# A change to a kernel

A Trainium2 kernel in Tile. Each change is traced through the code before it is run; then its result is given, and at the end why.

## The inputs

The reference program's inputs, by name, type and shape:

~~~text
x: float32 [8, 512, 512]
itok_B_0_15: int32 [8]
itok_B_34_63: int32 [8]
fside_Bx16xSxS_0: float32 [8, 16, 512, 512]
itok_B_0_7: int32 [8]
condB_dt: float32 [8]
mask_Bx1xSxS_bk0: bool [8, 1, 512, 512]
L0_cond_down_W: float32 [128, 512]
L0_cond_down_b: float32 [128]
L0_cond_up_W: float32 [512, 128]
L0_cond_up_b: float32 [512]
L0_cond_expert_W: float32 [16, 128, 128]
L0_cond_expert_b: float32 [16, 128]
L0_cond_domain_emb: float32 [16, 128]
L0_cond_ln_gamma: float32 [512]
L0_cond_ln_beta: float32 [512]
L1_cond_W_ada: float32 [512, 1024]
L1_cond_b_ada: float32 [1024]
L1_cond_Wq: float32 [512, 512]
L1_cond_bq: float32 [512]
L1_cond_Wk: float32 [512, 512]
L1_cond_bk: float32 [512]
L1_cond_Wv: float32 [512, 512]
L1_cond_bv: float32 [512]
L1_cond_Wo: float32 [512, 512]
L1_cond_bo: float32 [512]
L1_cond_W1: float32 [512, 2048]
L1_cond_b1: float32 [2048]
L1_cond_W2: float32 [2048, 512]
L1_cond_b2: float32 [512]
L1_cond_g2: float32 [512]
L1_cond_beta2: float32 [512]
L2_cond_Wi: float32 [8, 512, 2048]
L2_cond_bi: float32 [8, 2048]
L2_cond_Wo: float32 [8, 2048, 512]
L2_cond_bo: float32 [8, 512]
L2_cond_gamma: float32 [8, 512]
L2_cond_beta: float32 [8, 512]
L3_cond_A_grid: float32 [2, 512, 512]
L3_cond_B_grid: float32 [3, 512, 512]
~~~

## The kernel

This version passes the check below.

~~~python
import math
from contextlib import ExitStack
from itertools import chain
import numpy as np
import concourse.bass as bass
import concourse.tile as tile
from concourse import mybir
from concourse.bass import ds
from concourse.masks import make_identity
from concourse._compat import with_exitstack
F32 = mybir.dt.float32
BF = mybir.dt.bfloat16
FR = mybir.dt.float32r
I32 = mybir.dt.int32
U8 = mybir.dt.uint8
AF = mybir.ActivationFunctionType
ALU = mybir.AluOpType
PSUM = bass.MemoryType.PSUM
DRAM = bass.MemoryType.DRAM
P = 128
S = 512
D = 512
KC = D // P
H = 16
HD = 32
A = 128
NE0 = 16
NE2 = 8
FF = 2048
NF = FF // P
MASKED = -1.0e30
ORDER = mybir.DependencyInfo(mybir.DependencyClass.NoSync, mybir.DependencyReason.DATA)
JW = P + 2
EV = 4
LAG = 2
BEHIND = 2
AHEAD = 3
BACKS = {1: (0,), 2: (1,), 3: (2,), 5: (3,), 6: (4,)}
LO1, LO2 = "vv", "gg"
def run(main, *others):
    for n, _ in enumerate(main):
        for start, every, g in others:
            if n >= start and (n - start) % every == 0:
                next(g, None)
    for _, _, g in others:
        for _ in g:
            pass
class K:
    def __init__(self, tc, ins, outs, nb):
        self.tc, self.nc, self.i, self.o, self.nb = tc, tc.nc, ins, outs, nb
    def split(self, hi, lo, src, hi_eng="v", lo_eng="v"):
        nc = self.nc
        if hi_eng == "v":
            nc.vector.tensor_copy(hi, src)
        else:
            nc.scalar.activation(hi, src, AF.Copy)
        eng = nc.vector if lo_eng == "v" else nc.gpsimd
        return eng.tensor_tensor(lo, src, hi.bitcast(F32), ALU.subtract)
    def mm3(self, ps, terms, start=True, stop=True):
        n = len(terms)
        for t, (lh, ll, rh, rl) in enumerate(terms):
            mm = self.nc.tensor.matmul
            mm(ps, lh, rh, start=start and t == 0, stop=False)
            mm(ps, lh, rl, start=False, stop=False)
            mm(ps, ll, rh, start=False, stop=stop and t == n - 1)
    def setup(self, cp):
        nc, tc, i, nb = self.nc, self.tc, self.i, self.nb
        self.ident = cp.tile([P, P], F32, name="ident")
        make_identity(nc, self.ident)
        self.mhalf = cp.tile([P, KC], F32, name="mhalf")
        nc.gpsimd.memset(self.mhalf, -0.5)
        self.cols = cp.tile([P, i["cols"].shape[1]], F32, name="cols")
        nc.sync.dma_start(self.cols, i["cols"])
        c = self.cols
        self.c_downb, self.c_bada = c[:, 0:1], c[:, 1:9]
        self.c_bq, self.c_bk, self.c_bv, self.c_bo = c[:, 9:13], c[:, 13:17], c[:, 17:21], c[:, 21:25]
        self.c_b1, self.c_b2, self.c_g2, self.c_beta2 = c[:, 25:41], c[:, 41:45], c[:, 45:49], c[:, 49:53]
        ti = cp.tile([P, 3, nb], I32, name="ti")
        for n, k in enumerate(("tok0", "tok1", "tok2")):
            nc.sync.dma_start(ti[:, n, :], i[k].unsqueeze(0).to_broadcast([P, nb]))
        tf = cp.tile([P, 3, nb], F32, name="tf")
        nc.vector.tensor_copy(tf, ti)
        w = cp.tile([P, 4, nb], F32, name="tw")
        self.valid = cp.tile([P, nb], F32, name="valid")
        self.invalid = cp.tile([P, nb], F32, name="invalid")
        nc.vector.tensor_scalar(w[:, 0, :], tf[:, 0, :], 0.0, None, ALU.is_ge)
        nc.vector.tensor_scalar(w[:, 1, :], tf[:, 0, :], float(NE0), None, ALU.is_lt)
        nc.vector.tensor_tensor(self.valid, w[:, 0, :], w[:, 1, :], ALU.mult)
        nc.vector.tensor_scalar(self.invalid, self.valid, -1.0, 1.0, ALU.mult, ALU.add)
        self.idx = cp.tile([P, 2, nb], I32, name="idx")
        nc.vector.tensor_scalar(w[:, 2, :], tf[:, 0, :], 0.0, float(NE0 - 1), ALU.max, ALU.min)
        nc.vector.tensor_copy(self.idx[:, 0, :], w[:, 2, :])
        nc.vector.tensor_scalar(w[:, 3, :], tf[:, 2, :], 0.0, float(NE2), ALU.is_lt, ALU.mult)
        nc.vector.tensor_tensor(w[:, 3, :], w[:, 3, :], tf[:, 2, :], ALU.add)
        nc.vector.tensor_scalar(w[:, 3, :], w[:, 3, :], 0.0, float(NE2 - 1), ALU.max, ALU.min)
        nc.vector.tensor_copy(self.idx[:, 1, :], w[:, 3, :])
        dt = cp.tile([P, nb], F32, name="dt")
        nc.sync.dma_start(dt, i["dt"].unsqueeze(0).to_broadcast([P, nb]))
        self.b1s = cp.tile([P, NF], F32, name="b1s")
        nc.vector.tensor_scalar(self.b1s, self.c_b1, 0.851, None, ALU.mult)
        self.hdt = cp.tile([P, nb], F32, name="hdt")
        nc.vector.tensor_scalar(self.hdt, dt, 0.5, None, ALU.mult)
        self.tf = tf
        self.ada = cp.tile([P, 8, nb], F32, name="ada")
    def embed(self, sp, pp):
        nc, i, nb = self.nc, self.i, self.nb
        t = self.tf[:, 1, :]
        wada = []
        for n in range(2):
            w = sp.tile([P, KC, D], F32, tag="wst", bufs=2, name=f"wada{n}")
            nc.sync.dma_start(w, i["w_ada"][:, n * D : (n + 1) * D].rearrange("(c p) n -> p c n", p=P))
            wada.append(w)
        freq = sp.tile([P, 2], F32, name="freq")
        nc.sync.dma_start(freq, i["freq"])
        q = sp.tile([P, 4, nb], F32, name="q")
        qh = sp.tile([P, nb], FR, name="qh")
        v = nc.vector
        v.tensor_scalar(q[:, 0, :], t, 0.01, None, ALU.mult)
        v.tensor_copy(qh, q[:, 0, :])
        v.tensor_tensor(q[:, 1, :], q[:, 0, :], qh.bitcast(F32), ALU.subtract)
        v.scalar_tensor_tensor(q[:, 2, :], qh.bitcast(F32), -100.0, t, ALU.mult, ALU.add)
        v.scalar_tensor_tensor(q[:, 2, :], q[:, 1, :], -100.0, q[:, 2, :], ALU.mult, ALU.add)
        v.scalar_tensor_tensor(q[:, 3, :], q[:, 2, :], 0.01, q[:, 0, :], ALU.mult, ALU.add)
        v.tensor_scalar(q[:, 3, :], q[:, 3, :], 4000.0, None, ALU.mult)
        e = sp.tile([P, KC, nb], F32, name="e")
        k = sp.tile([P, KC, nb], F32, name="k")
        r = sp.tile([P, KC, nb], F32, name="r")
        for cc in range(KC):
            v.tensor_scalar(e[:, cc, :], q[:, 3, :], freq[:, cc % 2 : cc % 2 + 1], None, ALU.mult)
        big = 12582912.0
        for hf, quarter in ((0, 0.0), (1, 0.25)):
            sl = slice(2 * hf, 2 * hf + 2)
            v.tensor_scalar(k[:, sl, :], e[:, sl, :], float(np.float32(1.0 / (2.0 * math.pi))), quarter, ALU.mult, ALU.add)
        v.tensor_scalar(k, k, big, None, ALU.add)
        v.tensor_scalar(k, k, big, None, ALU.subtract)
        p1 = 6.28125
        p2 = float(np.float32(math.floor((2.0 * math.pi - p1) * 2.0**22) / 2.0**22))
        p3 = float(np.float32(2.0 * math.pi - p1 - p2))
        v.scalar_tensor_tensor(r, k, -p1, e, ALU.mult, ALU.add)
        v.scalar_tensor_tensor(r, k, -p2, r, ALU.mult, ALU.add)
        v.scalar_tensor_tensor(r, k, -p3, r, ALU.mult, ALU.add)
        v.tensor_scalar(r[:, 2:4, :], r[:, 2:4, :], math.pi / 2.0, None, ALU.add)
        pi = float(np.nextafter(np.float32(math.pi), np.float32(0)))
        v.tensor_scalar(r, r, -pi, pi, ALU.max, ALU.min)
        em = sp.tile([P, KC, nb], F32, name="em")
        nc.scalar.activation(em, r, AF.Sin)
        nc.scalar.activation(em, em, AF.Silu)
        for m in range(8):
            ps = pp.tile([P, nb], F32, tag="ps", bufs=6, name=f"ada{m}")
            for kc in range(KC):
                nc.tensor.matmul(ps, wada[m // 4][:, kc, m % 4 * P : (m % 4 + 1) * P], em[:, kc, :], start=kc == 0, stop=kc == KC - 1)
            v.tensor_scalar(self.ada[:, m, :], ps, self.c_bada[:, m : m + 1], None, ALU.add)
        v.tensor_scalar(self.ada[:, 0:4, :], self.ada[:, 0:4, :], 1.0, None, ALU.add)
    def setup_grids(self):
        nc, i = self.nc, self.i
        g, sp = nc.gpsimd, self.sp
        self.grid = []
        for jc in range(4):
            t = []
            for n, tag in enumerate(("u", "ym", "yp", "vp", "vm")):
                t.append(sp.tile([P, 4, JW], F32, tag=tag, bufs=1, name=f"gin{jc}_{n}"))
                nc.sync.dma_start(t[n], i["grids"][jc][:, n])
            b2, b0, a0, b1, a1 = t
            o = sp.tile([P, 6, 4, JW], F32, tag="gr", bufs=1, name=f"gout{jc}")
            g.tensor_scalar(o[:, 0], b2, 0.5, 0.0, ALU.mult, ALU.add)
            g.tensor_tensor(o[:, 1], b0, a0, ALU.subtract)
            g.tensor_tensor(o[:, 2], b0, a0, ALU.add)
            g.tensor_tensor(o[:, 3], b1, a1, ALU.subtract)
            g.tensor_tensor(o[:, 4], b1, a1, ALU.add)
            g.tensor_tensor(o[:, 5], b0, b1, ALU.add)
            g.tensor_scalar(o[:, 5], o[:, 5], -2.0, 0.0, ALU.mult, ALU.add)
            d = self.dp.tile([P, 6, 4, JW], F32, name=f"grid{jc}")
            nc.sync.dma_start(d, o)
            self.grid.append(d)
            yield
    def rstd(self, pool, mv, eps, name):
        nc = self.nc
        n = mv.shape[1]
        ve = pool.tile([P, n], F32, tag="ve", name=f"ve_{name}")
        nc.vector.tensor_scalar(ve, mv[:, :, 1], eps, None, ALU.add)
        rs = pool.tile([P, n], F32, tag="rs", name=f"rs_{name}")
        nc.gpsimd.tensor_tensor(rs, ve, self.mhalf[:, 0:n], ALU.pow)
        return rs
    def phase_a1(self, kp):
        nc, tc, i, nb, dp = self.nc, self.tc, self.i, self.nb, self.dp
        v, s, g, pe, sy = nc.vector, nc.scalar, nc.gpsimd, nc.tensor, nc.sync
        self.x1_d, self.qk_d, self.v_d = [], [], []
        with ExitStack() as es:
            sp = es.enter_context(tc.tile_pool(name="a1", bufs=1))
            pp = es.enter_context(tc.tile_pool(name="a1ps", bufs=1, space=PSUM))
            def weight(wp, name, src, shape, scale=None):
                st = sp.tile([P, 4, D], F32, tag="wst", bufs=2, name=f"st_{name}")
                view = st if len(shape) == 3 and shape[1] == 4 and shape[2] == D else None
                if view is None:
                    n = shape[1] * (shape[2] if len(shape) == 3 else 1)
                    view = st.rearrange("p a b -> p (a b)")[:, 0:n]
                    if len(shape) == 3:
                        view = view.rearrange("p (a b) -> p a b", a=shape[1])
                sy.dma_start(view, src)
                if scale is not None:
                    v.tensor_scalar(view, view, scale, None, ALU.mult)
                hi = wp.tile(shape, FR, name=f"{name}h")
                lo = wp.tile(shape, FR, name=f"{name}l")
                self.split(hi, lo, view, "s", "v")
                return hi, lo
            dnh, dnl = weight(sp, "dn", i["downT"].rearrange("(c p) a -> p c a", p=P), [P, KC, A])
            uph, upl = weight(sp, "up", i["upT"], [P, D])
            qs = 1.0 / math.sqrt(HD)
            wsrc = lambda n: i[n].rearrange("(c p) n -> p c n", p=P)
            upb = sp.tile([P, D], F32, name="upb")
            sy.dma_start(upb, i["upb"].unsqueeze(0).to_broadcast([P, D]))
            gb = sp.tile([P, D], F32, name="gb")
            sy.dma_start(gb, i["ln0g"].unsqueeze(0).to_broadcast([P, D]))
            bb = sp.tile([P, D], F32, name="bb")
            sy.dma_start(bb, i["ln0b"].unsqueeze(0).to_broadcast([P, D]))
            bqs = kp.tile([P, KC], F32, name="bqs")
            v.tensor_scalar(bqs, self.c_bq, qs, None, ALU.mult)
            W = {}
            def front(b):
                xT = sp.tile([P, KC, S], F32, tag="xT", bufs=1, name=f"xT{b}")
                sy.dma_start(xT, i["xT"][b].rearrange("(c p) t -> p c t", p=P))
                xh = sp.tile([P, KC, S], FR, tag="xh", bufs=1, name=f"xh{b}")
                xl = sp.tile([P, KC, S], FR, tag="xl", bufs=1, name=f"xl{b}")
                for kc in range(KC):
                    self.split(xh[:, kc, :], xl[:, kc, :], xT[:, kc, :], "s", "v" if kc % 2 else "g")
                we = sp.tile([P, A], F32, tag="we", bufs=2, name=f"we{b}")
                ec = sp.tile([P, 2], F32, tag="ec", bufs=2, name=f"ec{b}")
                r = sy.value_load(self.idx[0:1, 0, b : b + 1], min_val=0, max_val=NE0 - 1)
                sy.dma_start(we, i["exW"][ds(r, 1)].rearrange("e p n -> p (e n)"))
                sy.dma_start(ec, i["exb"][ds(r, 1)].rearrange("e p n -> p (e n)"))
                t0 = sp.tile([P, A], F32, tag="wi", bufs=1, name=f"wi{b}")
                v.tensor_scalar(t0, self.ident, self.invalid[:, b : b + 1], None, ALU.mult)
                v.scalar_tensor_tensor(we, we, self.valid[:, b : b + 1], t0, ALU.mult, ALU.add)
                eb = sp.tile([P, 1], F32, tag="eb", bufs=2, name=f"eb{b}")
                v.scalar_tensor_tensor(eb, ec[:, 0:1], self.valid[:, b : b + 1], ec[:, 1:2], ALU.mult, ALU.add)
                weh = sp.tile([P, A], FR, tag="weh", bufs=2, name=f"weh{b}")
                wel = sp.tile([P, A], FR, tag="wel", bufs=2, name=f"wel{b}")
                self.split(weh, wel, we)
                ps = pp.tile([P, S], F32, tag="ps", bufs=6, name=f"dn{b}")
                self.mm3(ps, [(dnh[:, kc], dnl[:, kc], xh[:, kc], xl[:, kc]) for kc in range(KC)])
                h = sp.tile([P, S], F32, tag="h", bufs=2, name=f"h{b}")
                s.activation(h, ps, AF.Gelu, bias=self.c_downb)
                hh = sp.tile([P, S], FR, tag="hh", bufs=2, name=f"hh{b}")
                hl = sp.tile([P, S], FR, tag="hl", bufs=2, name=f"hl{b}")
                self.split(hh, hl, h)
                ps = pp.tile([P, S], F32, tag="ps", bufs=6, name=f"ex{b}")
                self.mm3(ps, [(weh, wel, hh, hl)])
                eh = sp.tile([P, S], FR, tag="hh", bufs=2, name=f"eh{b}")
                el = sp.tile([P, S], FR, tag="hl", bufs=2, name=f"el{b}")
                s.activation(eh, ps, AF.Identity, bias=eb)
                v.scalar_tensor_tensor(el, ps, eb, eh.bitcast(F32), ALU.add, ALU.subtract)
                xn = sp.tile([P, 4, D], F32, tag="xn", bufs=2, name=f"xn{b}")
                sy.dma_start(xn, i["x"][b].rearrange("(t p) d -> p t d", p=P))
                st = sp.tile([P, 4, 6], F32, tag="st", bufs=2, name=f"st{b}")
                mv = sp.tile([P, 4, 2], F32, tag="mv", bufs=2, name=f"mv{b}")
                for t in range(4):
                    g.tensor_tensor(xn[:, t, :], xn[:, t, :], upb, ALU.add)
                    ps = pp.tile([P, S], F32, tag="ps", bufs=6, name=f"up{b}_{t}")
                    tk = slice(t * P, (t + 1) * P)
                    self.mm3(ps, [(eh[:, tk], el[:, tk], uph, upl)])
                    v.tensor_tensor(xn[:, t, :], ps, xn[:, t, :], ALU.add)
                    v.bn_stats(st[:, t, :], xn[:, t, :])
                    v.bn_aggr(mv[:, t, :], st[:, t, :])
                rs = self.rstd(sp, mv, 1e-5, f"a{b}")
                st1 = sp.tile([P, 4, 6], F32, tag="st", bufs=2, name=f"st1{b}")
                mv1 = sp.tile([P, 4, 2], F32, tag="mv", bufs=2, name=f"mv1{b}")
                for t in range(4):
                    z = xn[:, t, :]
                    v.scalar_tensor_tensor(z, z, mv[:, t, 0:1], gb, ALU.subtract, ALU.mult)
                    v.scalar_tensor_tensor(z, z, rs[:, t : t + 1], bb, ALU.mult, ALU.add)
                    v.bn_stats(st1[:, t, :], z)
                    v.bn_aggr(mv1[:, t, :], st1[:, t, :])
                if b == 0:
                    self.embed(sp, pp)
                rs1 = self.rstd(sp, mv1, 1e-5, f"b{b}")
                nm1 = sp.tile([P, 4], F32, tag="nm1", bufs=2, name=f"nm1{b}")
                v.scalar_tensor_tensor(nm1, mv1[:, :, 0], -1.0, rs1, ALU.mult, ALU.mult)
                for t in range(4):
                    z = xn[:, t, :]
                    g.tensor_scalar(z, z, rs1[:, t : t + 1], nm1[:, t : t + 1], ALU.mult, ALU.add)
                x1h = kp.tile([P, KC, S], FR, tag="x1h", bufs=AHEAD, name=f"x1h{b}")
                x1l = kp.tile([P, KC, S], FR, tag="x1l", bufs=AHEAD, name=f"x1l{b}")
                x1_d = dp.tile([P, KC, S], F32, name=f"x1_d{b}")
                for dc in range(KC):
                    pt = pp.tile([P, S], F32, tag="tr", bufs=2, name=f"tr{b}_{dc}")
                    for t in range(4):
                        pe.transpose(pt[:, t * P : (t + 1) * P], xn[:, t, dc * P : (dc + 1) * P], self.ident)
                    x1 = sp.tile([P, S], F32, tag="x1", bufs=2, name=f"x1{b}_{dc}")
                    s.activation(x1, pt, AF.Identity, bias=self.ada[:, 4 + dc, b : b + 1], scale=self.ada[:, dc, b : b + 1])
                    self.split(x1h[:, dc, :], x1l[:, dc, :], x1)
                    sy.dma_start(x1_d[:, dc, :], x1)
                self.x1_d.append(x1_d)
                made[b] = x1h, x1l
            self.bqs, self.W, made = bqs, {}, {}
            for b in range(nb):
                front(b)
                if b == 0:
                    for n in "qkv":
                        self.W[n] = weight(kp, f"w{n}", i[f"w{n}"].rearrange("(c p) n -> p c n", p=P), [P, KC, D], qs if n == "q" else None)
                for c in BACKS.get(b, ()):
                    bank = lambda name: pp.tile([P, S], F32, tag="ps", bufs=6, name=name)
                    run(self.back(c, made.pop(c), kp, bank))
            return made
    def back(self, b, x1, kp, bank):
        nc, dp = self.nc, self.dp
        v, s, sy = nc.vector, nc.scalar, nc.sync
        x1h, x1l = x1
        qk_d = dp.tile([H, 3, HD, 2, S], F32, name=f"qk_d{b}")
        for n, (w, bias) in enumerate((("q", self.bqs), ("k", self.c_bk))):
            wh, wl = self.W[w]
            for m in range(KC):
                cs = slice(m * P, (m + 1) * P)
                ps = bank(f"{w}{b}_{m}")
                for kc in range(KC):
                    self.mm3(ps, [(wh[:, kc, cs], wl[:, kc, cs], x1h[:, kc], x1l[:, kc])], kc == 0, kc == KC - 1)
                    yield
                ph = kp.tile([P, S], FR, tag="ph", bufs=2, name=f"{w}h{b}_{m}")
                pl = kp.tile([P, S], FR, tag="pl", bufs=2, name=f"{w}l{b}_{m}")
                s.activation(ph, ps, AF.Identity, bias=bias[:, m : m + 1])
                v.scalar_tensor_tensor(pl, ps, bias[:, m : m + 1], ph.bitcast(F32), ALU.add, ALU.subtract)
                for j, part in enumerate((ph, ph, pl) if n == 0 else (ph, pl, ph)):
                    sy.dma_start(qk_d[4 * m : 4 * m + 4, j, :, n], part.bitcast(F32))
        self.qk_d.append(qk_d)
        v_d = dp.tile([P, 4, D], F32, name=f"v_d{b}")
        wh, wl = self.W["v"]
        for t in range(4):
            tk = slice(t * P, (t + 1) * P)
            ps = bank(f"v{b}_{t}")
            for kc in range(KC):
                self.mm3(ps, [(x1h[:, kc, tk], x1l[:, kc, tk], wh[:, kc], wl[:, kc])], kc == 0, kc == KC - 1)
                yield
            vt = kp.tile([P, D], F32, tag="vt", bufs=2, name=f"vt{b}_{t}")
            s.activation(vt, ps, AF.Copy)
            sy.dma_start(v_d[:, t, :], vt)
        self.v_d.append(v_d)
    def launch(self):
        nb, tc = self.nb, self.tc
        self.n_ev = self.n_bank = self.n_side = self.n_pair = 0
        self.acc = self.last_func = None
        none = iter(())
        manual = lambda es: es.enter_context(tc.manual_schedule(engines={mybir.EngineType.PE}))
        with ExitStack() as es:
            with ExitStack() as before:
                kp = before.enter_context(tc.tile_pool(name="kp", bufs=1, side="right"))
                x1 = self.phase_a1(kp)
                self.ap = es.enter_context(tc.tile_pool(name="at", bufs=1, reuse_waits="tile"))
                self.pp = es.enter_context(tc.tile_pool(name="mps", bufs=1, space=PSUM, reuse_waits="tile"))
                manual(es)
                backs = chain.from_iterable(self.back(b, x1[b], kp, self.side_bank) for b in sorted(x1))
                run(backs, (0, 1, self.attention(0)))
            self.sp = es.enter_context(tc.tile_pool(name="m", bufs=1, side="right", reuse_waits="tile"))
            run(self.project(0))
            run(self.enter1(0))
            leave = none
            for b in range(nb):
                more = b + 1 < nb
                run(
                    self.layer1(b),
                    (0, 1, self.attention(b + 1) if more else none),
                    (12, 8, leave),
                    (16, 24, none if b else self.setup_grids()),
                )
                self.leave1(b)
                run(self.project(b + 1) if more else none)
                run(
                    self.layer2(b),
                    (8, 6, self.enter1(b + 1) if more else none),
                    (16, 8, self.layer3(b - 1) if b else none),
                )
                leave = self.leave2(b)
                next(leave)
            run(leave)
            run(self.layer3(nb - 1))
    def side_bank(self, name):
        self.n_side += 1
        return self.pp.tile([P, S], F32, tag=f"acc{self.n_side % 2}", bufs=1, name=name)
    def bank(self, shape, name):
        self.n_bank += 1
        n = self.n_bank % 6
        tag = "s" if self.acc is not None or n < 3 else ("acc2", "acc3", "h")[n - 3]
        return self.pp.tile(shape, F32, tag=tag, bufs=3 if tag == "s" else 1, name=name)
    def op_pair(self, name):
        self.n_pair += 1
        pool = self.ap if self.n_pair % 2 else self.sp
        return [pool.tile([P, KC, S], FR, tag=f"x{t}", bufs=1, name=f"{name}{t}") for t in "hl"]
    def attention(self, b):
        after = self.last_func
        nc, i, sp, pp = self.nc, self.i, self.ap, self.pp
        v, s, g, pe, sy = nc.vector, nc.scalar, nc.gpsimd, nc.tensor, nc.sync
        mk = sp.tile([P, 4, S], U8, tag="mk", bufs=1, name=f"mk{b}")
        sy.dma_start(mk, i["mask"][b].rearrange("(c p) k -> p c k", p=P))
        mn = sp.tile([P, 4, S], BF, tag="mn", bufs=1, name=f"mn{b}")
        g.tensor_scalar(mn, mk, MASKED, 0.0, ALU.mult, ALU.add)
        ch, cl = self.ctx = self.op_pair(f"ctx{b}")
        tiles = [(m, hf, h, c) for m in range(KC) for hf in range(2) for h in range(4) for c in range(2)]
        vts, qks, group = {}, {}, {}
        def scores(m, hf, h, c):
            nonlocal after, fs
            if (hf, h, c) == (0, 0, 0):
                vt = vts[m] = sp.tile([P, 4, P], F32, tag="vt", bufs=2, name=f"vt{b}_{m}")
                sy.dma_start(vt, self.v_d[b][:, :, m * P : (m + 1) * P])
            if (hf, c) == (0, 0):
                t = qks[m, h] = sp.tile([96, 2, S], FR, tag="qk", bufs=5, name=f"qk{b}_{m}_{h}")
                sy.dma_start(t.bitcast(F32), self.qk_d[b][4 * m + h].rearrange("j d n t -> (j d) n t"))
            if (h, c) == (0, 0):
                group[m, hf] = (
                    sp.tile([P, 4, 2], F32, tag="nmx", bufs=2, name=f"nmx{b}_{m}_{hf}"),
                    sp.tile([P, 2, 4], F32, tag="sm", bufs=3, name=f"sm{b}_{m}_{hf}"),
                    [],
                )
            nmx, sm, pts = group[m, hf]
            if c == 0:
                pts.append(sp.tile([P, 4, 256], F32, tag="pT", bufs=6, name=f"pT{b}_{m}_{hf}_{h}"))
                fs = sp.tile([P, 2, S], F32, tag="fs", bufs=2, name=f"fs{b}_{m}_{h}_{hf}")
                fsrc = i["fside"][b, 4 * m + h, hf * 256 : (hf + 1) * 256]
                sy.dma_start(fs, fsrc.rearrange("(c p) k -> p c k", p=P))
            qc = 2 * hf + c
            nm = f"{b}_{m}_{h}_{qc}"
            t = qks[m, h]
            g.tensor_tensor(fs[:, c, :], fs[:, c, :], mn[:, qc, :], ALU.add)
            ps = self.bank([P, S], f"sc{nm}")
            pe.matmul(ps, t[:, 0, qc * P : (qc + 1) * P], t[:, 1, :], start=True, stop=True)
            sb = sp.tile([P, S], F32, tag="sb", bufs=2, name=f"sb{nm}")
            v.tensor_tensor_reduce(sb, ps, fs[:, c, :], -1.0, 3.0e38, ALU.add, ALU.min, nmx[:, h, c : c + 1])
            pr = sp.tile([P, S], F32, tag="pr", bufs=BEHIND + 1, name=f"pr{nm}")
            ex = s.activation(pr, sb, AF.Exp, bias=nmx[:, h, c : c + 1], scale=-1.0, accum_out=sm[:, c, h : h + 1])
            if after is not None:
                self.tc.add_manual_dep(ex.ins, after.ins.name, ORDER, reason="one table after the other")
                after = None
            return pr
        def transposed(pr, m, hf, h, c):
            pt = self.bank([P, 4, P], f"pt{b}_{m}_{hf}_{h}_{c}")
            for kc in range(4):
                pe.transpose(pt[:, kc, :], pr[:, kc * P : (kc + 1) * P], self.ident)
            dst = group[m, hf][2][h][:, :, c * P : (c + 1) * P]
            if self.n_ev % EV == EV - 1:
                v.tensor_copy(dst, pt)
            else:
                s.activation(dst, pt, AF.Copy)
            self.n_ev += 1
        def weighted(m, hf):
            nm = f"{b}_{m}_{hf}"
            _, sm, pts = group.pop((m, hf))
            av = self.bank([P, 256], f"av{nm}")
            for kc in range(4):
                for h in range(4):
                    hs = slice(h * HD, (h + 1) * HD)
                    pe.matmul(av[hs, :], vts[m][:, kc, hs], pts[h][:, kc, :], start=kc == 0, stop=kc == 3)
            ri = sp.tile([P, 2, 4], F32, tag="ri", bufs=2, name=f"ri{nm}")
            v.reciprocal(ri, sm)
            rb = sp.tile([P, 2, 4, HD], F32, tag="rb", bufs=1, name=f"rb{nm}")
            v.tensor_copy(rb, ri.unsqueeze(3).to_broadcast([P, 2, 4, HD]))
            pR = self.bank([P, 2, P], f"pR{nm}")
            for c in range(2):
                pe.transpose(pR[:, c, :], rb[:, c].rearrange("p h d -> p (h d)"), self.ident)
            R = sp.tile([P, 256], F32, tag="R", bufs=1, name=f"R{nm}")
            s.activation(R, pR.rearrange("p c q -> p (c q)"), AF.Copy)
            ct = sp.tile([P, 256], F32, tag="ct", bufs=1, name=f"ct{nm}")
            v.tensor_tensor(ct, av, R, ALU.mult)
            qs = slice(hf * 256, (hf + 1) * 256)
            bv = self.c_bv[:, m : m + 1]
            s.activation(ch[:, m, qs], ct, AF.Identity, bias=bv)
            v.scalar_tensor_tensor(cl[:, m, qs], ct, bv, ch[:, m, qs].bitcast(F32), ALU.add, ALU.subtract)
        fs, waiting = None, []
        for n, tl in enumerate(tiles):
            waiting.append((scores(*tl), *tl))
            yield
            if len(waiting) > BEHIND:
                transposed(*waiting.pop(0))
            if n % 8 == 3 and n > 8:
                weighted(*tiles[n - 8][:2])
            yield
        for tl in waiting:
            transposed(*tl)
            yield
        weighted(*tiles[-1][:2])
        yield
    def stream(self, name, src, lo="gg"):
        sp = self.sp
        out = []
        for k in range(2):
            wt = sp.tile([P, 512], F32, tag=f"wt{k}", bufs=2, name=f"wt{name}_{k}")
            self.nc.sync.dma_start(wt, src[:, 512 * k : 512 * (k + 1)])
            wh = sp.tile([P, 512], FR, tag=f"wh{k}", bufs=2, name=f"wh{name}_{k}")
            wl = sp.tile([P, 512], FR, tag=f"wl{k}", bufs=2, name=f"wl{name}_{k}")
            self.split(wh, wl, wt, "s", lo[k])
            out.append((wh, wl))
        return out
    def norm(self, b, src, cols, eps):
        nc, sp, pp = self.nc, self.sp, self.pp
        zt = sp.tile([P, 4, D], F32, tag="zt", bufs=2, name=f"zt{b}_{eps}")
        st = sp.tile([P, 4, 6], F32, tag="st", bufs=2, name=f"st{b}_{eps}")
        mv = sp.tile([P, 4, 2], F32, tag="mv", bufs=2, name=f"mv{b}_{eps}")
        for t in range(4):
            pt = self.bank([P, S], f"nt{b}_{eps}_{t}")
            for dc in range(KC):
                nc.tensor.transpose(pt[:, dc * P : (dc + 1) * P], src[:, dc, cols(t)], self.ident)
            nc.scalar.activation(zt[:, t, :], pt, AF.Copy)
            nc.vector.bn_stats(st[:, t, :], zt[:, t, :])
            nc.vector.bn_aggr(mv[:, t, :], st[:, t, :])
            yield
        return zt, mv, self.rstd(sp, mv, eps, f"m{b}_{eps}")
    def project(self, b):
        nc, sp, pp = self.nc, self.sp, self.pp
        v, sy = nc.vector, nc.sync
        ch, cl = self.ctx
        x2 = sp.tile([P, KC, S], F32, tag="x2", bufs=1, name=f"x2_{b}")
        for dc in range(KC):
            if dc % 2 == 0:
                w = self.stream(f"o{b}_{dc}", self.i["wo"][dc // 2])
            wh, wl = w[dc % 2]
            x1 = sp.tile([P, S], F32, tag="ht", bufs=2, name=f"x1r{b}_{dc}")
            sy.dma_start(x1, self.x1_d[b][:, dc, :])
            ps = self.bank([P, S], f"wo{b}_{dc}")
            self.mm3(ps, [(wh[:, kc * P : (kc + 1) * P], wl[:, kc * P : (kc + 1) * P], ch[:, kc], cl[:, kc]) for kc in range(KC)])
            v.scalar_tensor_tensor(x2[:, dc, :], ps, self.c_bo[:, dc : dc + 1], x1, ALU.add, ALU.add)
            yield
        self.x2 = x2
    def enter1(self, b):
        nc, sp, pp, x2 = self.nc, self.sp, self.pp, self.x2
        v, s, pe = nc.vector, nc.scalar, nc.tensor
        zt, mv, rs = yield from self.norm(b, x2, lambda t: slice(t * P, (t + 1) * P), 1e-5)
        for _ in range(LAG):
            yield
        hh, hl = self.op_pair(f"h{b}")
        for t in range(4):
            z = zt[:, t, :]
            v.tensor_scalar(z, z, mv[:, t, 0:1], rs[:, t : t + 1], ALU.subtract, ALU.mult)
        for dc in range(KC):
            pt = self.bank([P, S], f"hT{b}_{dc}")
            for t in range(4):
                pe.transpose(pt[:, t * P : (t + 1) * P], zt[:, t, dc * P : (dc + 1) * P], self.ident)
            ht = sp.tile([P, S], F32, tag="ht", bufs=2, name=f"ht{b}_{dc}")
            s.activation(ht, pt, AF.Identity, bias=self.c_beta2[:, dc : dc + 1], scale=self.c_g2[:, dc : dc + 1])
            self.split(hh[:, dc, :], hl[:, dc, :], ht)
            yield
        self.entered = x2, hh, hl
    def ffn(self, nm, xh, xl, wsrc, bcols, func):
        nc, sp, pp = self.nc, self.sp, self.pp
        acc = self.acc = [pp.tile([P, S], F32, tag=f"acc{dc}", bufs=1, name=f"acc{nm}_{dc}") for dc in range(KC)]
        def second(f, w, gh, gl):
            wh, wl = w
            for dc in range(KC):
                cs = slice(dc * P, (dc + 1) * P)
                self.mm3(acc[dc], [(wh[:, cs], wl[:, cs], gh, gl)], f == 0, f == NF - 1)
                yield
        late = None
        for f in range(NF):
            (wh, wl), w2 = self.stream(f"{nm}_{f}", wsrc(f), LO1 if func is None else LO2)
            ps = pp.tile([P, S], F32, tag="h", bufs=1, name=f"h{nm}_{f}")
            for kc in range(KC):
                cs = slice(kc * P, (kc + 1) * P)
                self.mm3(ps, [(wh[:, cs], wl[:, cs], xh[:, kc], xl[:, kc])], kc == 0, kc == KC - 1)
                if kc < KC - 1:
                    yield
            gt = sp.tile([P, S], F32, tag="gt", bufs=1, name=f"g{nm}_{f}")
            bias = bcols[:, f : f + 1]
            if func is None:
                at = nc.scalar.activation(gt, ps, AF.Tanh, bias=self.b1s[:, f : f + 1], scale=0.851)
                nc.gpsimd.tensor_scalar(gt, gt, 0.5, 0.5, ALU.mult, ALU.add)
                nc.vector.scalar_tensor_tensor(gt, ps, bias, gt, ALU.add, ALU.mult)
            else:
                at = nc.scalar.activation(gt, ps, func, bias=bias)
            gh = sp.tile([P, S], FR, tag="gh", bufs=2, name=f"gh{nm}_{f}")
            gl = sp.tile([P, S], FR, tag="gl", bufs=2, name=f"gl{nm}_{f}")
            self.behind = self.split(gh, gl, gt)
            yield
            if late is not None:
                yield from second(*late)
            late = (f, w2, gh, gl)
        self.last_func = at
        yield from second(*late)
    def layer1(self, b):
        self.res, hh, hl = self.entered
        return self.ffn(f"1_{b}", hh, hl, lambda f: self.i["wf1"][f], self.c_b1, None)
    def leave1(self, b):
        sp, v = self.sp, self.nc.vector
        acc, x2 = self.acc, self.res
        xh, xl = self.op_pair(f"x3{b}")
        for dc in range(KC):
            x3 = sp.tile([P, S], F32, tag="ht", bufs=2, name=f"x3_{b}_{dc}")
            v.scalar_tensor_tensor(x3, acc[dc], self.c_b2[:, dc : dc + 1], x2[:, dc, :], ALU.add, ALU.add)
            self.split(xh[:, dc, :], xl[:, dc, :], x3)
        self.x3 = xh, xl
    def layer2(self, b):
        i, sp, sy = self.i, self.sp, self.nc.sync
        xh, xl = self.x3
        r = sy.value_load(self.idx[0:1, 1, b : b + 1], min_val=0, max_val=NE2 - 1)
        ec = sp.tile([P, NF + KC], F32, tag="ec", bufs=2, name=f"ec_{b}")
        sy.dma_start(ec, i["e2c"][ds(r, 1)].rearrange("e p n -> p (e n)"))
        self.e2 = r, ec
        return self.ffn(f"2_{b}", xh, xl, lambda f: i["wf2"][ds(r, 1), f].rearrange("e p n -> p (e n)"), ec, AF.Gelu)
    def leave2(self, b):
        nc, i, sp = self.nc, self.i, self.sp
        v, sy = nc.vector, nc.sync
        acc, (xh, xl), (r, ec) = self.acc, self.x3, self.e2
        rT = sp.tile([P, KC, S], F32, tag="zt", bufs=2, name=f"rT{b}")
        for dc in range(KC):
            bo = ec[:, NF + dc : NF + dc + 1]
            v.scalar_tensor_tensor(rT[:, dc, :], acc[dc], bo, xh[:, dc, :].bitcast(F32), ALU.add, ALU.add)
        for dc in range(KC):
            v.tensor_tensor(rT[:, dc, :], rT[:, dc, :], xl[:, dc, :].bitcast(F32), ALU.add)
        yield
        f, mv, rs = yield from self.norm(b, rT, lambda t: slice(t, None, 4), 1e-12)
        gb = []
        for n in range(2):
            t = sp.tile([P, D], F32, tag="ht", bufs=2, name=f"gb{b}_{n}")
            sy.dma_start(t, i["e2g"][ds(r, 1), n].to_broadcast([P, D]))
            gb.append(t)
        for t in range(4):
            z = f[:, t, :]
            v.scalar_tensor_tensor(z, z, mv[:, t, 0:1], gb[0], ALU.subtract, ALU.mult)
        for t in range(4):
            z = f[:, t, :]
            v.scalar_tensor_tensor(z, z, rs[:, t : t + 1], gb[1], ALU.mult, ALU.add)
        self.f = f
    def beyond(self, dst, Z, Y, sign, sl, shape, name):
        v = self.nc.vector
        w = [self.sp.tile(shape, F32, tag=f"by{n}", bufs=1, name=f"by{n}{name}") for n in range(2)]
        w, u = (x[sl] for x in w)
        tt, stt = v.tensor_tensor, v.scalar_tensor_tensor
        tt(w, Z(0), Y(0), ALU.add)
        tt(w, w, Z(2), ALU.add)
        tt(w, w, Y(2), ALU.add)
        stt(w, w, 4.0, Z(3), ALU.mult, ALU.subtract)
        tt(w, w, Y(3), ALU.subtract)
        stt(w, Z(1), -6.0, w, ALU.mult, ALU.add)
        stt(w, Y(1), -6.0, w, ALU.mult, ALU.add)
        tt(u, Z(0), Y(0), ALU.subtract)
        tt(u, u, Z(1), ALU.subtract)
        tt(u, u, Y(1), ALU.add)
        stt(u, u, 3.0, Z(2), ALU.mult, ALU.add)
        tt(u, u, Y(2), ALU.subtract)
        stt(w, u, float(sign), w, ALU.mult, ALU.add)
        v.tensor_scalar(dst, w, 0.5, None, ALU.mult)
    def layer3(self, b):
        nc, sp, f = self.nc, self.sp, self.f
        v, g, sy = nc.vector, nc.gpsimd, nc.sync
        tile_ = lambda shape, tag, jc, bufs=1: sp.tile(shape, F32, tag=tag, bufs=bufs, name=f"{tag}{b}_{jc}")
        for jc in range(4):
            c0 = jc * P
            gr = tile_([P, 6, 4, JW], "gr", jc)
            sy.dma_start(gr, self.grid[jc])
            l0, l1 = (1 if jc == 0 else 0), (JW - 1 if jc == 3 else JW)
            fw = f[:, :, c0 - 1 + l0 : c0 - 1 + l1]
            fo = f[:, :, c0 : c0 + P]
            own = slice(1, JW - 1)
            u = tile_([P, 4, JW], "u", jc)
            at = v.tensor_tensor(u[:, :, l0:l1], gr[:, 0, :, l0:l1], fw, ALU.mult)
            self.tc.add_manual_dep(at.ins, self.behind.ins.name, ORDER, reason="fills the second layer's time")
            for edge, o in ((0, 1), (JW - 1, -1)):
                if (edge == 0 and jc == 0) or (edge and jc == 3):
                    x = lambda k: u[:, :, edge + k * o : edge + k * o + 1]
                    v.tensor_tensor(x(0), x(1), x(2), ALU.subtract)
                    v.scalar_tensor_tensor(x(0), x(0), 3.0, x(3), ALU.mult, ALU.add)
            dd = tile_([P, 4, P], "dd", jc)
            v.tensor_tensor(dd, u[:, :, 2:JW], u[:, :, 0:P], ALU.subtract)
            vp = tile_([P, 5, P], "vp", jc)
            vm = tile_([P, 5, P], "vm", jc)
            v.tensor_tensor(vp[:, 0:4], gr[:, 1, :, own], fo, ALU.mult)
            v.tensor_tensor(vp[:, 0:4], vp[:, 0:4], dd, ALU.add)
            v.tensor_tensor(vm[:, 1:5], gr[:, 2, :, own], fo, ALU.mult)
            v.tensor_tensor(vm[:, 1:5], vm[:, 1:5], dd, ALU.subtract)
            yield
            s0, s1 = slice(0, 1), slice(96, 128)
            self.beyond(vm[s0, 0, :], lambda k: vm[s0, k + 1, :], lambda k: vp[s0, k, :], 1, s0, [P, P], f"t{b}_{jc}")
            lg = tile_([P, P], "lg", jc)
            self.beyond(lg[s1, :], lambda k: vm[s1, 4 - k, :], lambda k: vp[s1, 3 - k, :], -1, s1, [P, P], f"l{b}_{jc}")
            sy.dma_start(vm[1:P, 0, :], vm[0 : P - 1, 4, :])
            sy.dma_start(vp[0 : P - 1, 4, :], vp[1:P, 0, :])
            sy.dma_start(vp[P - 1 : P, 4, :], lg[P - 1 : P, :])
            yield
            ym = tile_([P, 4, JW], "ym", jc)
            yp = tile_([P, 4, JW], "yp", jc)
            v.tensor_tensor(ym[:, :, 1:l1], gr[:, 3, :, 1:l1], f[:, :, c0 : c0 - 1 + l1], ALU.mult)
            v.tensor_tensor(yp[:, :, l0 : JW - 1], gr[:, 4, :, l0 : JW - 1], f[:, :, c0 - 1 + l0 : c0 + P], ALU.mult)
            al = (slice(None),)
            if jc == 0:
                c = lambda x: (lambda k: x[:, :, 1 + k])
                self.beyond(yp[:, :, 0], c(yp), c(ym), 1, al, [P, 4], f"f{b}")
            if jc == 3:
                c = lambda x: (lambda k: x[:, :, JW - 2 - k])
                self.beyond(ym[:, :, JW - 1], c(yp), c(ym), -1, al, [P, 4], f"r{b}")
            a = tile_([P, 4, P], "a", jc, 2)
            g.tensor_tensor(a, gr[:, 5, :, own], fo, ALU.mult)
            g.tensor_tensor(a, a, vp[:, 1:5], ALU.add)
            g.tensor_tensor(a, a, vm[:, 0:4], ALU.add)
            v.tensor_tensor(dd, ym[:, :, 2:JW], yp[:, :, 0:P], ALU.add)
            v.tensor_tensor(a, a, dd, ALU.add)
            v.scalar_tensor_tensor(a, a, self.hdt[:, b : b + 1], fo, ALU.mult, ALU.add)
            v.tensor_scalar(a, a, 0.0, None, ALU.max)
            sy.dma_start(self.o["out"][b].rearrange("(p i) d -> p i d", i=4)[:, :, c0 : c0 + P], a)
            yield
@with_exitstack
def tile_kernel(ctx: ExitStack, tc: tile.TileContext, ins, outs, nb):
    k = K(tc, ins, outs, nb)
    cp = ctx.enter_context(tc.tile_pool(name="const", bufs=1))
    k.dp = ctx.enter_context(tc.tile_pool(name="dram", bufs=1, space=DRAM))
    k.setup(cp)
    k.launch()
    return k
def _layout(n):
    c = np.ascontiguousarray
    col = lambda a: a.reshape(-1, P).T
    j = lambda *a: np.concatenate(a, axis=-1)
    w = lambda w1, w2: j(
        w1.reshape(w1.shape[:-2] + (KC, P, NF, P)).swapaxes(-4, -2).reshape(w1.shape[:-2] + (NF, P, KC * P)),
        w2.reshape(w2.shape[:-2] + (NF, P, D)),
    )
    half = D // 2
    freq = np.exp(np.arange(half, dtype=np.float32) * np.float32(-math.log(10000.0) / (half - 1))).astype(np.float32)
    e2 = lambda a: a.reshape(NE2, -1, P).swapaxes(1, 2)
    g = {k: np.asarray(a) for k, a in n.items()}
    L0 = lambda k: g["L0_cond_" + k]
    L1 = lambda k: g["L1_cond_" + k]
    L2 = lambda k: g["L2_cond_" + k]
    ag, bg = g["L3_cond_A_grid"], g["L3_cond_B_grid"]
    at = np.clip(np.arange(4)[:, None] * P - 1 + np.arange(JW)[None], 0, S - 1)
    grids = np.stack([bg[2], bg[0], ag[0], bg[1], ag[1]])[:, :, at].reshape(5, P, 4, 4, JW).transpose(3, 1, 0, 2, 4)
    out = {
        "x": g["x"],
        "xT": g["x"].swapaxes(1, 2),
        "tok0": g["itok_B_0_15"],
        "tok1": g["itok_B_34_63"],
        "tok2": g["itok_B_0_7"],
        "dt": g["condB_dt"],
        "fside": g["fside_Bx16xSxS_0"],
        "mask": g["mask_Bx1xSxS_bk0"][:, 0],
        "downT": L0("down_W").T,
        "upT": L0("up_W").T,
        "upb": L0("up_b"),
        "exW": L0("expert_W").swapaxes(1, 2),
        "exb": np.stack([L0("expert_b"), L0("domain_emb")], axis=-1),
        "ln0g": L0("ln_gamma"),
        "ln0b": L0("ln_beta"),
        "w_ada": L1("W_ada"),
        "wq": L1("Wq"),
        "wk": L1("Wk"),
        "wv": L1("Wv"),
        "wo": L1("Wo").reshape(KC, P, 2, 2, P).transpose(2, 1, 3, 0, 4).reshape(2, P, 1024),
        "wf1": w(L1("W1"), L1("W2")),
        "wf2": w(L2("Wi"), L2("Wo")),
        "e2c": j(e2(L2("bi")), e2(L2("bo"))),
        "e2g": np.stack([L2("gamma"), L2("beta")], axis=1),
        "cols": j(
            col(L0("down_b")), col(L1("b_ada")), col(L1("bq")), col(L1("bk")), col(L1("bv")), col(L1("bo")),
            col(L1("b1")), col(L1("b2")), col(L1("g2")), col(L1("beta2")),
        ),
        "freq": freq.reshape(2, P).T,
        "grids": grids,
    }
    return {k: c(a) for k, a in out.items()}
def kernel(**inputs):
    import concourse.bacc as bacc
    from concourse.bass_utils import run_bass_kernel_spmd as run
    nc = bacc.Bacc("TRN2", target_bir_lowering=False, num_devices=1)
    arrays = {f"in_{k}": a for k, a in _layout(inputs).items()}
    ins = {
        k[3:]: nc.dram_tensor(k, a.shape, mybir.dt.from_np(a.dtype), kind="ExternalInput").ap() for k, a in arrays.items()
    }
    shape = inputs["x"].shape
    outs = {"out": nc.dram_tensor("out", shape, F32, kind="ExternalOutput").ap()}
    with tile.TileContext(nc, schedule_with_timeline_sim=True) as tc:
        tile_kernel(tc, ins, outs, shape[0])
    r = run(nc, [arrays], core_ids=[0])
    return r.results[0]["out"]
~~~

## The check

Each version is built for the chip and then run in the instruction-level simulator with its race detector on. The run must end, and the outputs must be finite and agree with the reference within bounds. A version can fail by a data race, a semaphore race, a deadlock, NaN or inf, wrong values, a read of memory that it has not written, or a refusal by the build. The simulator fills memory that was never written with NaN and refuses most reads of bytes that still belong to an earlier tile. Tile gives a tile its slot at its first write; tiles of one tag take their slots in the order in which the code first writes them, while other ready work may be reordered; a deadlock over slots is found when the kernel is built.

## Change 1, to the kernel above

~~~diff
--- before.py
+++ after.py
@@ -35,7 +35,7 @@
 LAG = 2
 BEHIND = 2
 AHEAD = 3
-BACKS = {1: (0,), 2: (1,), 3: (2,), 5: (3,), 6: (4,)}
+STEPS = [0, 0, 49, 48, 48, 48, 48, 32]
 LO1, LO2 = "vv", "gg"
 def run(main, *others):
     for n, _ in enumerate(main):
@@ -146,7 +146,7 @@
         nc.scalar.activation(em, r, AF.Sin)
         nc.scalar.activation(em, em, AF.Silu)
         for m in range(8):
-            ps = pp.tile([P, nb], F32, tag="ps", bufs=6, name=f"ada{m}")
+            ps = pp.tile([P, nb], F32, tag="ps", bufs=3, name=f"ada{m}")
             for kc in range(KC):
                 nc.tensor.matmul(ps, wada[m // 4][:, kc, m % 4 * P : (m % 4 + 1) * P], em[:, kc, :], start=kc == 0, stop=kc == KC - 1)
             v.tensor_scalar(self.ada[:, m, :], ps, self.c_bada[:, m : m + 1], None, ALU.add)
@@ -155,9 +155,10 @@
         nc, i = self.nc, self.i
         g, sp = nc.gpsimd, self.sp
         self.grid = []
+        self.edge_d = [[[self.dp.tile([1, 10 * P], F32, name=f"edge{n}{jc}{e}") for e in range(2)] for jc in range(4)] for n in range(2)]
         for jc in range(4):
             t = []
-            for n, tag in enumerate(("u", "ym", "yp", "vp", "vm")):
+            for n, tag in enumerate(("u", "ym", "yp", "vv", "lg")):
                 t.append(sp.tile([P, 4, JW], F32, tag=tag, bufs=1, name=f"gin{jc}_{n}"))
                 nc.sync.dma_start(t[n], i["grids"][jc][:, n])
             b2, b0, a0, b1, a1 = t
@@ -206,7 +207,6 @@
             dnh, dnl = weight(sp, "dn", i["downT"].rearrange("(c p) a -> p c a", p=P), [P, KC, A])
             uph, upl = weight(sp, "up", i["upT"], [P, D])
             qs = 1.0 / math.sqrt(HD)
-            wsrc = lambda n: i[n].rearrange("(c p) n -> p c n", p=P)
             upb = sp.tile([P, D], F32, name="upb")
             sy.dma_start(upb, i["upb"].unsqueeze(0).to_broadcast([P, D]))
             gb = sp.tile([P, D], F32, name="gb")
@@ -236,14 +236,14 @@
                 weh = sp.tile([P, A], FR, tag="weh", bufs=2, name=f"weh{b}")
                 wel = sp.tile([P, A], FR, tag="wel", bufs=2, name=f"wel{b}")
                 self.split(weh, wel, we)
-                ps = pp.tile([P, S], F32, tag="ps", bufs=6, name=f"dn{b}")
+                ps = pp.tile([P, S], F32, tag="ps", bufs=3, name=f"dn{b}")
                 self.mm3(ps, [(dnh[:, kc], dnl[:, kc], xh[:, kc], xl[:, kc]) for kc in range(KC)])
                 h = sp.tile([P, S], F32, tag="h", bufs=2, name=f"h{b}")
                 s.activation(h, ps, AF.Gelu, bias=self.c_downb)
                 hh = sp.tile([P, S], FR, tag="hh", bufs=2, name=f"hh{b}")
                 hl = sp.tile([P, S], FR, tag="hl", bufs=2, name=f"hl{b}")
                 self.split(hh, hl, h)
-                ps = pp.tile([P, S], F32, tag="ps", bufs=6, name=f"ex{b}")
+                ps = pp.tile([P, S], F32, tag="ps", bufs=3, name=f"ex{b}")
                 self.mm3(ps, [(weh, wel, hh, hl)])
                 eh = sp.tile([P, S], FR, tag="hh", bufs=2, name=f"eh{b}")
                 el = sp.tile([P, S], FR, tag="hl", bufs=2, name=f"el{b}")
@@ -255,7 +255,7 @@
                 mv = sp.tile([P, 4, 2], F32, tag="mv", bufs=2, name=f"mv{b}")
                 for t in range(4):
                     g.tensor_tensor(xn[:, t, :], xn[:, t, :], upb, ALU.add)
-                    ps = pp.tile([P, S], F32, tag="ps", bufs=6, name=f"up{b}_{t}")
+                    ps = pp.tile([P, S], F32, tag="ps", bufs=3, name=f"up{b}_{t}")
                     tk = slice(t * P, (t + 1) * P)
                     self.mm3(ps, [(eh[:, tk], el[:, tk], uph, upl)])
                     v.tensor_tensor(xn[:, t, :], ps, xn[:, t, :], ALU.add)
@@ -292,15 +292,20 @@
                 self.x1_d.append(x1_d)
                 made[b] = x1h, x1l
             self.bqs, self.W, made = bqs, {}, {}
+            banks = [lambda name: pp.tile([P, S], F32, tag="kq", bufs=3, name=name)]
+            bank = lambda name: banks[-1](name)
+            backs = chain.from_iterable(self.back(b, made.pop(b), kp, bank) for b in range(nb))
             for b in range(nb):
-                front(b)
+                with tc.high_priority(1000):
+                    front(b)
                 if b == 0:
                     for n in "qkv":
-                        self.W[n] = weight(kp, f"w{n}", i[f"w{n}"].rearrange("(c p) n -> p c n", p=P), [P, KC, D], qs if n == "q" else None)
-                for c in BACKS.get(b, ()):
-                    bank = lambda name: pp.tile([P, S], F32, tag="ps", bufs=6, name=name)
-                    run(self.back(c, made.pop(c), kp, bank))
-            return made
+                        src = i[f"w{n}"].rearrange("(c p) n -> p c n", p=P)
+                        self.W[n] = weight(kp, f"w{n}", src, [P, KC, D], qs if n == "q" else None)
+                for _ in range(STEPS[b]):
+                    next(backs)
+            banks.append(self.side_bank)
+            return backs
     def back(self, b, x1, kp, bank):
         nc, dp = self.nc, self.dp
         v, s, sy = nc.vector, nc.scalar, nc.sync
@@ -310,10 +315,11 @@
             wh, wl = self.W[w]
             for m in range(KC):
                 cs = slice(m * P, (m + 1) * P)
-                ps = bank(f"{w}{b}_{m}")
                 for kc in range(KC):
+                    yield
+                    if kc == 0:
+                        ps = bank(f"{w}{b}_{m}")
                     self.mm3(ps, [(wh[:, kc, cs], wl[:, kc, cs], x1h[:, kc], x1l[:, kc])], kc == 0, kc == KC - 1)
-                    yield
                 ph = kp.tile([P, S], FR, tag="ph", bufs=2, name=f"{w}h{b}_{m}")
                 pl = kp.tile([P, S], FR, tag="pl", bufs=2, name=f"{w}l{b}_{m}")
                 s.activation(ph, ps, AF.Identity, bias=bias[:, m : m + 1])
@@ -325,10 +331,11 @@
         wh, wl = self.W["v"]
         for t in range(4):
             tk = slice(t * P, (t + 1) * P)
-            ps = bank(f"v{b}_{t}")
             for kc in range(KC):
+                yield
+                if kc == 0:
+                    ps = bank(f"v{b}_{t}")
                 self.mm3(ps, [(x1h[:, kc, tk], x1l[:, kc, tk], wh[:, kc], wl[:, kc])], kc == 0, kc == KC - 1)
-                yield
             vt = kp.tile([P, D], F32, tag="vt", bufs=2, name=f"vt{b}_{t}")
             s.activation(vt, ps, AF.Copy)
             sy.dma_start(v_d[:, t, :], vt)
@@ -342,11 +349,10 @@
         with ExitStack() as es:
             with ExitStack() as before:
                 kp = before.enter_context(tc.tile_pool(name="kp", bufs=1, side="right"))
-                x1 = self.phase_a1(kp)
+                backs = self.phase_a1(kp)
                 self.ap = es.enter_context(tc.tile_pool(name="at", bufs=1, reuse_waits="tile"))
                 self.pp = es.enter_context(tc.tile_pool(name="mps", bufs=1, space=PSUM, reuse_waits="tile"))
                 manual(es)
-                backs = chain.from_iterable(self.back(b, x1[b], kp, self.side_bank) for b in sorted(x1))
                 run(backs, (0, 1, self.attention(0)))
             self.sp = es.enter_context(tc.tile_pool(name="m", bufs=1, side="right", reuse_waits="tile"))
             run(self.project(0))
@@ -655,21 +661,26 @@
                     v.scalar_tensor_tensor(x(0), x(0), 3.0, x(3), ALU.mult, ALU.add)
             dd = tile_([P, 4, P], "dd", jc)
             v.tensor_tensor(dd, u[:, :, 2:JW], u[:, :, 0:P], ALU.subtract)
-            vp = tile_([P, 5, P], "vp", jc)
-            vm = tile_([P, 5, P], "vm", jc)
+            vv = tile_([P, 2, 5, P], "vv", jc)
+            vm, vp = vv[:, 0], vv[:, 1]
             v.tensor_tensor(vp[:, 0:4], gr[:, 1, :, own], fo, ALU.mult)
             v.tensor_tensor(vp[:, 0:4], vp[:, 0:4], dd, ALU.add)
             v.tensor_tensor(vm[:, 1:5], gr[:, 2, :, own], fo, ALU.mult)
             v.tensor_tensor(vm[:, 1:5], vm[:, 1:5], dd, ALU.subtract)
             yield
-            s0, s1 = slice(0, 1), slice(96, 128)
-            self.beyond(vm[s0, 0, :], lambda k: vm[s0, k + 1, :], lambda k: vp[s0, k, :], 1, s0, [P, P], f"t{b}_{jc}")
-            lg = tile_([P, P], "lg", jc)
-            self.beyond(lg[s1, :], lambda k: vm[s1, 4 - k, :], lambda k: vp[s1, 3 - k, :], -1, s1, [P, P], f"l{b}_{jc}")
+            ed = tile_([16, 8, 16], "ed", jc, 2)
+            for e in range(2):
+                src = self.edge_d[b % 2][jc][e]
+                sy.dma_start(src, vv[e * (P - 1) : e * (P - 1) + 1].rearrange("o n r c -> o (n r c)"))
+                src = src.rearrange("o (r w c) -> (o w) r c", c=16, r=10)
+                sy.dma_start(ed[8 * e : 8 * e + 8], src[:, 8:0:-1] if e else src[:, 1:9])
             sy.dma_start(vm[1:P, 0, :], vm[0 : P - 1, 4, :])
             sy.dma_start(vp[0 : P - 1, 4, :], vp[1:P, 0, :])
-            sy.dma_start(vp[P - 1 : P, 4, :], lg[P - 1 : P, :])
-            yield
+            yield
+            eo = tile_([16, 16], "eo", jc, 2)
+            self.beyond(eo, lambda k: ed[:, k], lambda k: ed[:, 4 + k], 1, slice(0, 16), [16, 16], f"e{b}_{jc}")
+            sy.dma_start(vm[0:1, 0, :].rearrange("o (w c) -> o w c", c=16), eo[0:8])
+            sy.dma_start(vp[P - 1 : P, 4, :].rearrange("o (w c) -> o w c", c=16), eo[8:16])
             ym = tile_([P, 4, JW], "ym", jc)
             yp = tile_([P, 4, JW], "yp", jc)
             v.tensor_tensor(ym[:, :, 1:l1], gr[:, 3, :, 1:l1], f[:, :, c0 : c0 - 1 + l1], ALU.mult)
~~~

### Trace

1. Hunks in order.
- `BACKS` gives way to `STEPS = [0, 0, 49, 48, 48, 48, 48, 32]`.
- `embed` and `front`: PSUM tag `ps` goes from 6 to 3 buffers.
- `setup_grids`: 16 new DRAM tiles `edge_d`, each [1, 1280] fp32; staging tags `vp`, `vm` become `vv`, `lg`.
- Unused `wsrc` is removed.
- `phase_a1`: new PSUM tag `kq` (3 buffers), one chained generator `backs`, `front` under `tc.high_priority(1000)`.
- `back`: `yield` moves ahead of each matmul group; `bank` is called at `kc == 0`.
- `launch` runs the remainder of `backs`.
- `layer3`: `vm`, `vp` become halves of `vv` [P, 2, 5, P]; rows 0 and 127 go through DRAM into `ed` [16, 8, 16]; one `beyond` writes `eo` [16, 16]; two DMAs put it back.

2. PSUM in `a1ps`: `ps` 3, `kq` 3, `tr` 2, which is 8 banks, the full count. Each `ps` tile in `front` is read before the next-but-two is written, so 3 slots close no cycle there.

3. Step counting. One `back` has 2·4·4 + 4·4 = 48 yields, each ahead of its matmuls. `len(STEPS)` is 8, which fits `nb` = 8.
- After `front(2)`: 49 steps. Steps 1 to 48 stop at the yields of `back(0)`; step 49 runs its last matmuls and the `vt` store, pops `made[1]` and stops at the first yield of `back(1)`.
- After `front(3)`: total 97, `back(1)` is complete and `made[2]` popped. After 4, 5, 6: totals 145, 193, 241, so `back(2)`, `back(3)`, `back(4)` are complete and `made[5]` is popped with `front(6)` done.
- After `front(7)`: total 273 = 5·48 + 33. The generator stands at yield 33 of `back(5)`, the first of the v part. The q and k groups are closed and evacuated, and no `kq` tile is half accumulated when `a1ps` closes.
- `banks.append(self.side_bank)` then serves the rest, and `self.pp` exists before `run(backs, ...)`.
Every pop finds its key.

4. Do the `x1h` slots (`bufs=AHEAD`, 3) deadlock? `front(3)` needs the slot of batch 0, whose readers in `back(0)` are traced before it. `front(7)` needs that of batch 4, complete at total 241. While `a1ps` is open, `back(c)` needs, beside `x1h`, `x1l` and the biases, only `kq`, `ph`, `pl`, `vt` and the weights. The weights stage through `wst`, shared with `wada0/1` in `embed`, which are written earlier and released by the `ada` matmuls inside `front(0)`. The priority changes only the order among ready work. No cycle appears in the printed lines. `attention(0)` finds `qk_d[0]` and `v_d[0]` appended.

5. Staging tags in `setup_grids`. Five distinct tags remain, so the five inputs are live together. `vv` is sized to max(2080, 5120) = 5120 bytes, against 2560 + 2560 before. `lg` grows from 512 to 2080 bytes; `ed` adds 2·512 and `eo` 2·64. Growth is under 3 KiB per partition; the total is not formed here. `edge_d` is created on the first step of `setup_grids` during `layer1(0)`, before `layer3(0)` runs in `layer2(1)`.

6. Who writes `vv` before it is first read? Rows along the free axis, r = 5n + row: r 0 to 4 are `vm` rows 0 to 4, r 5 to 9 are `vp` rows 0 to 4. Before the first `yield` the writes are:
- `v.tensor_tensor(vp[:, 0:4], ...)`, covering r 5 to 8;
- `v.tensor_tensor(vm[:, 1:5], ...)`, covering r 1 to 4.
Rows r 0 (`vm[:, 0]`) and r 9 (`vp[:, 4]`) have no writer yet, on any partition.

7. The new read, trip b = 0, jc = 0, e = 0: `sy.dma_start(src, vv[0:1].rearrange("o n r c -> o (n r c)"))`. It reads all 1280 elements of partition 0, that is r 0 to 9. Elements 0 to 127 are `vm[0, 0, :]` and 1152 to 1279 are `vp[0, 4, :]`.
Is either written earlier? `vm[0:1, 0, :]` is written by the `eo[0:8]` DMA, which depends on this very read through `ed` and `beyond`. `vp[0 : P - 1, 4, :]` is written by a shift DMA traced after the loop over `e`, so it is ordered behind this read as a later write. For e = 1, partition 127: r 0 comes from `sy.dma_start(vm[1:P, 0, :], ...)`, traced later, and r 9 from the `eo[8:16]` DMA, later again. Both edge DMAs therefore read 1024 bytes that this tile has not written.

8. What do those bytes hold? Tag `vv` has one slot of 5120 bytes. Its last user before `vv0_0` is `gin3_3`, 2080 bytes. If that tile sits at the slot's start, bytes 0 to 511 (r 0) still belong to `gin3_3`. Bytes 4608 to 5119 (r 9) lie past it and hold either nothing or data of tiles from the earlier pool `kp` on the same side. On jc = 1 to 3 and later batches, r 0 and r 9 belong to the previous `vv` tile, which wrote both rows. The simulator refuses most reads of bytes still belonging to an earlier tile, so the stop likely comes at this DMA. Even if the first trip met only never-written bytes, jc = 1 meets an earlier tile's bytes on every schedule.

9. Would the values have mattered? The reload takes `src[:, 1:9]` or `src[:, 8:0:-1]`, r 1 to 8 only, so the unwritten rows never reach `ed`. For e = 0: `ed[:, k]` = `vm[k+1]`, `ed[:, 4+k]` = `vp[k]`, as in the old call with sign 1. For e = 1: `ed[:, k]` = r 8−k = `vp[3-k]`, `ed[:, 4+k]` = r 4−k = `vm[4-k]`; Z and Y are swapped, `w` is symmetric in them and `u` changes sign, which reproduces sign −1. The arithmetic agrees with the old code; the fault is the read itself.

10. Build-time legality. `(o w) r c` merges a unit dim on the DRAM side, with contiguous 64-byte runs. The negative step of `8:0:-1` is on a DRAM middle dim; the Trainium skill does not say whether a DMA accepts it. `ed[8:16]` and `eo[8:16]` are touched at partition 8 only by DMA; `beyond` starts all operands at partition 0. The return DMA has destination [1, 8, 16] and source [8, 16], equal in count but unequal in rank; the builder's check is not printed. The `by0`, `by1` tiles shrink to at most [16, 16] and [P, 4].

11. Weighing. The generator counts, banks and slots close. Possible earlier stops are a build refusal over the reversed step, the rank mismatch or SBUF growth, none shown by printed lines. The read of r 0 and r 9 of `vv` before their writers is certain on every schedule once `layer3` runs. The run is expected to stop there, on a read of bytes that belong to an earlier tile.

Verdict before the run: it reads memory that it has not written, or goes out of bounds (chance of passing: 7 in 100).

### Result

The version read memory that it had not written, or went out of bounds.

~~~text
RuntimeError: Attempt to read data for sbuf tensor vv0_0_10037 (id: 1823) accessed memory that's potentially conflicting with
  - wvh_395 (line 203, id: 75)
  - gin3_3_6264 (line 162, id: 1055)
~~~

## Trying a fix

Steps 7 and 8 found this. The message's reader is `vv0_0`; `gin3_3` is the staging tile under r 0, while `wvh`, a weight from `kp`, likely lies under r 9. The repair must store only r 1 to 8, which the reload uses.

~~~diff
--- before.py
+++ after.py
@@ -672,5 +672,6 @@
             for e in range(2):
                 src = self.edge_d[b % 2][jc][e]
-                sy.dma_start(src, vv[e * (P - 1) : e * (P - 1) + 1].rearrange("o n r c -> o (n r c)"))
+                row = vv[e * (P - 1) : e * (P - 1) + 1].rearrange("o n r c -> o (n r c)")
+                sy.dma_start(src[:, P : 9 * P], row[:, P : 9 * P])
                 src = src.rearrange("o (r w c) -> (o w) r c", c=16, r=10)
                 sy.dma_start(ed[8 * e : 8 * e + 8], src[:, 8:0:-1] if e else src[:, 1:9])
~~~

Elements 128 to 1151 are r 1 to 8, all written by the four vector instructions before the first `yield`. The reload takes exactly those rows of `edge_d`, so nothing unwritten is read on either side. The build already accepted the reversed step and the return DMA, and no space total changes. What remains is a fault that the stop hid, such as an ordering slip around `edge_d` or `eo`; none shows in the printed lines. Chance of passing: 88 in 100.

The patched version passed the check.

The run confirms that storing only rows 1 to 8 clears the refused read; the patched version was not run on a chip. The patch cures the fault and keeps the merged `vv`, the DRAM path and the single `beyond` call. Elements 0 to 127 and 1152 to 1279 of each `edge_d` tile are now neither written nor read. That `wvh` lies under row 9 was a guess, marked likely.

## Why change 1 failed

The deciding rule comes from the check: most reads of bytes still owned by an earlier tile are refused, this DMA's among them, whether or not a later copy uses them. The kernel before the change read row 0 of `vm` and row 4 of `vp` only after those rows were written. By the code only the checker objects: the reload took rows 1 to 8, so stale bytes reached only unused DRAM (not run on a chip).

The trace in hindsight. Steps 6 and 7 decided it: rows 0 and 9 have no writer before the edge DMA. Step 8 named `gin3_3` and earlier `kp` tiles, and the stop came on the first trip.

Step 8 assumed `gin3_3` at the slot's start. The build finished, which closes the doubts on space, slot deadlock, the reversed DRAM step and the rank mismatch for the builder; the chip is not run. The patched version keeps the reversed step and the return DMAs as they were, and it passed, so no second fault was hidden from this check.

To carry over. For each read of a tile, above all a DMA that spans a merged tile, list which of the bytes it reads are written before it: a halo row filled later is an unwritten read for this check even if the next copy discards it.
